# A change to a kernel

A Trainium2 kernel in Tile. Each change is traced through the code before it is run; then its result is given, and at the end why.

## The inputs

From the reference program:

~~~python
kernel_name = 'mk_gnn_preln_d4_gnn_r16_18b6f2'
~~~

The reference program's inputs, by name, type and shape:

~~~text
x: float32 [3125, 128]
src: int32 [100000]
dst: int32 [100000]
edge_attr_16: float32 [100000, 16]
edge_type_8: int32 [100000]
edge_weight: float32 [100000]
L0_gnn_W: float32 [128, 128]
L0_gnn_att_src: float32 [8, 16]
L0_gnn_att_dst: float32 [8, 16]
L0_gnn_bias: float32 [128]
L0_gnn_gamma: float32 [128]
L0_gnn_beta: float32 [128]
L1_gnn_comp1: float32 [8, 8]
L1_gnn_V1: float32 [8, 128, 128]
L1_gnn_bias1: float32 [128]
L1_gnn_comp2: float32 [8, 8]
L1_gnn_V2: float32 [8, 128, 128]
L1_gnn_bias2: float32 [128]
L2_gnn_Wq: float32 [128, 512]
L2_gnn_bq: float32 [512]
L2_gnn_Wk: float32 [128, 512]
L2_gnn_bk: float32 [512]
L2_gnn_Wv: float32 [128, 512]
L2_gnn_bv: float32 [512]
L2_gnn_Wskip: float32 [128, 128]
L2_gnn_bskip: float32 [128]
L2_gnn_Wbeta: float32 [384]
L2_gnn_gn_weight: float32 [128]
L2_gnn_gn_bias: float32 [128]
L2_gnn_gn_mean_scale: float32 [128]
L3_gnn_ee_w1: float32 [16, 128]
L3_gnn_ee_b1: float32 [128]
L3_gnn_ee_g1: float32 [128]
L3_gnn_ee_bb1: float32 [128]
L3_gnn_ee_w2: float32 [128, 128]
L3_gnn_ee_b2: float32 [128]
L3_gnn_mlp_w1: float32 [128, 128]
L3_gnn_mlp_b1: float32 [128]
L3_gnn_mlp_g1: float32 [128]
L3_gnn_mlp_bb1: float32 [128]
L3_gnn_mlp_w2: float32 [128, 128]
L3_gnn_mlp_b2: float32 [128]
L3_gnn_mlp_g2: float32 [128]
L3_gnn_mlp_bb2: float32 [128]
~~~

## The kernel

This version passes the check below.

~~~python
from contextlib import ExitStack
import concourse.bass as bass
import concourse.tile as tile
from concourse import mybir
from concourse._compat import with_exitstack
from concourse.masks import make_identity
F32 = mybir.dt.float32
BF16 = mybir.dt.bfloat16
I32 = mybir.dt.int32
AF = mybir.ActivationFunctionType
OP = mybir.AluOpType
AX = mybir.AxisListType
PSUM = bass.MemoryType.PSUM
DRAM = bass.MemoryType.DRAM
N, B, NB, D = 3125, 125, 25, 128
E, NCK, G = 100000, 800, 8
NG = NCK // G
R, RH = 8, 4
NN = N * N
BIG = 1e30
PIECES = [(i * 500, min(500, N - i * 500)) for i in range(7)]
ROWS = ['L0_gnn_bias', 'L0_gnn_gamma', 'L0_gnn_beta', 'L2_gnn_bskip', 'L2_gnn_gn_weight',
        'L2_gnn_gn_bias', 'L2_gnn_gn_mean_scale', 'L3_gnn_ee_b2']
COLS = ['L1_gnn_bias1', 'L1_gnn_bias2', 'L3_gnn_ee_b1', 'L3_gnn_ee_g1', 'L3_gnn_ee_bb1',
        'L3_gnn_mlp_b1', 'L3_gnn_mlp_g1', 'L3_gnn_mlp_bb1', 'L3_gnn_mlp_b2', 'L3_gnn_mlp_g2',
        'L3_gnn_mlp_bb2']
def ap_of(t, offset, pattern):
    return bass.AP(tensor=t.tensor, offset=t.offset + offset, ap=pattern)
@with_exitstack
def gnn_kernel(ctx: ExitStack, tc: tile.TileContext, a: dict, out: bass.AP, upto=9):
    nc = tc.nc
    V, S, T, Q = nc.vector, nc.scalar, nc.tensor, nc.sync
    const = ctx.enter_context(tc.tile_pool(name="const", bufs=1))
    dram = ctx.enter_context(tc.tile_pool(name="dram", bufs=1, space=DRAM))
    cnt = dram.tile([NN + B, 1], F32, name="cnt")
    wadj = [dram.tile([NN + B, RH], F32, name=f"wadj{i}") for i in range(R // RH)]
    esum = dram.tile([N + B, D], F32, name="esum")
    ident = const.tile([128, 128], F32, name="ident")
    make_identity(nc, ident)
    ones = const.tile([128, 128], F32, name="ones")
    V.memset(ones, 1.0)
    eps5 = const.tile([128, 1], F32, name="eps5")
    V.memset(eps5, 1e-5)
    x = const.tile([B, NB, D], F32, name="x")
    Q.dma_start(x, a['x'].rearrange("(b p) f -> p b f", p=B))
    rows = const.tile([B, len(ROWS), D], F32, name="rows")
    Q.dma_start(rows, ap_of(a['rows'], 0, [[0, B], [D, len(ROWS)], [1, D]]))
    row = {n: rows[:, i, :] for i, n in enumerate(ROWS)}
    cols = const.tile([D, len(COLS)], F32, name="cols")
    Q.dma_start(cols, a['cols'])
    col = {n: cols[:, i:i + 1] for i, n in enumerate(COLS)}
    deg = const.tile([B, NB], F32, name="deg")
    def bcast(v, n=NB):
        return v[:, None, :].to_broadcast([v.shape[0], n, v.shape[1]])
    def scale_shift(p, mean, var, gamma, beta, name):
        sc = p.tile([D, 1], F32, name=name + "_sc")
        S.activation(sc, var, AF.Sqrt, bias=eps5)
        V.reciprocal(sc, sc)
        V.tensor_mul(sc, sc, gamma)
        sh = p.tile([D, 1], F32, name=name + "_sh")
        V.tensor_mul(sh, mean, sc)
        V.tensor_sub(sh, beta, sh)
        return sc, sh
    keep = ExitStack()
    kp = keep.enter_context(tc.tile_pool(name="keep", bufs=1))
    idx_w = kp.tile([B, NCK], I32, name="idx_w")
    vsum = kp.tile([B, NCK, 1 + R], F32, name="vsum")
    with tc.tile_pool(name="g1", bufs=1) as g1, tc.tile_pool(name="g2", bufs=2) as g2:
        src = g1.tile([B, NCK], I32, name="src")
        Q.dma_start(src, a['src_c'])
        dst = g1.tile([B, NCK], I32, name="dst")
        S.dma_start(dst, a['dst_c'])
        typ = g1.tile([B, NCK], I32, name="typ")
        Q.dma_start(typ, a['type_c'])
        wgt = g1.tile([B, NCK], F32, name="wgt")
        S.dma_start(wgt, a['weight_c'])
        ZW, ZR = N, 5
        zero = g1.tile([B, ZW], F32, name="zero")
        V.memset(zero, 0.0)
        def clear(t, width):
            per = NN // B * width
            for i, o in enumerate(range(0, per, ZR * ZW)):
                (Q, S)[i % 2].dma_start(ap_of(t, o, [[per, B], [ZW, ZR], [1, ZW]]),
                                        zero[:, None, :].to_broadcast([B, ZR, ZW]))
            Q.dma_start(ap_of(t, NN * width, [[width, B], [1, width]]), zero[:, :width])
        Q.dma_start(ap_of(esum, 0, [[NB * D, B], [1, N]]), zero)
        S.dma_start(ap_of(esum, N, [[NB * D, B], [1, NB * D - N]]), zero[:, :NB * D - N])
        Q.dma_start(ap_of(esum, N * D, [[D, B], [1, D]]), zero[:, :D])
        clear(cnt, 1)
        def load_attr(q):
            t = g2.tile([128, 4, B], F32, name="attr", bufs=4)
            (Q, S)[q % 2].dma_start(t, a['attr'][:, 4 * q:4 * q + 4, :])
            return t
        w1d = g1.tile([128, G, D], F32, name="w1d")
        V.memset(w1d, 0.0)
        for c in range(G):
            Q.dma_start(w1d[16 * c:16 * (c + 1), c, :], a['L3_gnn_ee_w1'])
        w1n = g1.tile([128, G, D], F32, name="w1n")
        shr = g1.tile([1, G, D], F32, name="shr")
        with tc.tile_pool(name="g_ps0", bufs=4, space=PSUM) as ps0:
            stats = g1.tile([D, NG // 4 * G, 6], F32, name="stats")
            for q in range(NG // 4):
                attr = load_attr(q)
                for c in range(G):
                    u = ps0.tile([D, 4 * B], F32, name="u")
                    T.matmul(u, w1d[:, c, :], attr, start=True, stop=True)
                    V.bn_stats(stats[:, q * G + c, :], u)
            mv = g1.tile([D, 2], F32, name="mv")
            V.bn_aggr(mv, stats.rearrange("p a b -> p (a b)"))
            for t in wadj:
                clear(t, RH)
            mb = g1.tile([D, 1], F32, name="mb")
            V.tensor_add(mb, mv[:, 0:1], col['L3_gnn_ee_b1'])
            sc, sh = scale_shift(g1, mb, mv[:, 1:2], col['L3_gnn_ee_g1'], col['L3_gnn_ee_bb1'], "ee")
            b1s = g1.tile([D, 1], F32, name="b1s")
            V.tensor_mul(b1s, col['L3_gnn_ee_b1'], sc)
            V.tensor_add(sh, sh, b1s)
            pr = ps0.tile([128, 2, D], F32, name="pr", bufs=1)
            T.matmul(pr[:, 0, :], sc.to_broadcast([D, 128]), ident, start=True, stop=True)
            T.matmul(pr[:, 1, :], sh.to_broadcast([D, 128]), ident, start=True, stop=True)
            V.tensor_mul(w1n, w1d, bcast(pr[:, 0, :], G))
            V.tensor_copy(shr, bcast(pr[0:1, 1, :], G))
        trash = g1.tile([B, 2], F32, name="trash")
        nc.gpsimd.iota(trash[:, 0:1], pattern=[[0, 1]], base=NN, channel_multiplier=1,
                       allow_small_or_imprecise_dtypes=True)
        nc.gpsimd.iota(trash[:, 1:2], pattern=[[0, 1]], base=N, channel_multiplier=1,
                       allow_small_or_imprecise_dtypes=True)
        keys = g1.tile([B, 2, NCK], F32, name="keys")
        V.scalar_tensor_tensor(keys[:, 0, :], dst, float(N), src, op0=OP.mult, op1=OP.add)
        V.scalar_tensor_tensor(keys[:, 1, :], src, float(N), dst, op0=OP.mult, op1=OP.add)
        key = [keys[:, 0, :], keys[:, 1, :], dst]
        away = g1.tile([B, 3, NCK], F32, name="away")
        for i, j in ((0, 0), (1, 0), (2, 1)):
            V.tensor_scalar(away[:, i, :], key[i], -1.0, trash[:, j:j + 1], op0=OP.mult, op1=OP.add)
        idx_c = g1.tile([B, NCK], I32, name="idx_c")
        idx_e = g1.tile([B, NCK], I32, name="idx_e")
        V.memset(vsum[:, :, 0:1], 1.0)
        for r in range(R):
            V.scalar_tensor_tensor(vsum[:, :, 1 + r], typ, float(r), wgt, op0=OP.is_equal, op1=OP.mult)
        earlier = g1.tile([B, B], F32, name="earlier")
        V.memset(earlier, 1.0)
        nc.gpsimd.affine_select(earlier, earlier, pattern=[[-1, B]], compare_op=OP.is_gt, fill=0.0,
                                base=0, channel_multiplier=1)
        with tc.tile_pool(name="g_psv", bufs=2, space=PSUM) as psv, \
                tc.tile_pool(name="g_psr", bufs=1, space=PSUM) as psr, \
                tc.tile_pool(name="g_pss", bufs=2, space=PSUM) as pss:
            for g in range(NG):
                if g % 4 == 0:
                    attr = load_attr(g // 4)
                gs = slice(g * G, (g + 1) * G)
                drow = g2.tile([B, G, B], I32, name="drow")
                Q.dma_start(drow, ap_of(a['dst_r'], g * G * B, [[0, B], [1, G * B]]))
                srow = g2.tile([B, G, B], I32, name="srow")
                S.dma_start(srow, ap_of(a['src_r'], g * G * B, [[0, B], [1, G * B]]))
                eqd = g2.tile([B, G, B], F32, name="eqd")
                V.tensor_tensor(eqd, drow, dst[:, gs, None].to_broadcast([B, G, B]), op=OP.is_equal)
                eqk = g2.tile([B, G, B], F32, name="eqk")
                V.tensor_tensor(eqk, srow, src[:, gs, None].to_broadcast([B, G, B]), op=OP.is_equal)
                V.tensor_mul(eqk, eqk, eqd)
                scr = g2.tile([B, G, B], F32, name="scr", bufs=1)
                rep = g2.tile([B, 2, G], F32, name="rep")
                for i, eq in enumerate((eqk, eqd)):
                    V.tensor_mul(scr, eq, bcast(earlier, G))
                    V.tensor_reduce(rep[:, i, :], scr, axis=AX.X, op=OP.add)
                V.tensor_scalar(rep, rep, 1.0, None, op0=OP.min)
                for i, (idx, k) in enumerate(((idx_c, 0), (idx_w, 0), (idx_e, 1))):
                    t = g2.tile([B, G], F32, name="t_idx")
                    V.tensor_mul(t, rep[:, k, :], away[:, i, gs])
                    V.tensor_add(idx[:, gs], t, key[i][:, gs])
                pv = psv.tile([B, G, 1 + R], F32, name="pv")
                for c in range(G):
                    T.matmul(pv[:, c, :], eqk[:, c, :], vsum[:, g * G + c, :], start=True, stop=True)
                V.tensor_copy(vsum[:, gs, :], pv)
                pe = psr.tile([B, 2, 4, D], F32, name="pe")
                for h in range(2):
                    T.matmul(pe[:, h], attr[:, g % 4, :], w1n[:, 4 * h:4 * h + 4, :], start=True, stop=False)
                    T.matmul(pe[:, h], ones[0:1, :B], shr[:, 4 * h:4 * h + 4, :], start=False, stop=True)
                enc = g2.tile([B, G, D], F32, name="enc")
                S.activation(enc, pe.rearrange("p h c d -> p (h c) d"), AF.Relu)
                pq = pss.tile([B, 2, 4, D], F32, name="pq")
                for c in range(G):
                    T.matmul(pq[:, c // 4, c % 4, :], eqd[:, c, :], enc[:, c, :], start=True, stop=True)
                es = g2.tile([B, G, D], F32, name="es")
                S.copy(es, pq.rearrange("p h c d -> p (h c) d"))
                for c in range(G):
                    k = g * G + c
                    nc.gpsimd.indirect_dma_start(
                        out=cnt, out_offset=bass.IndirectOffsetOnAxis(ap=idx_c[:, k:k + 1], axis=0),
                        in_=vsum[:, k, 0:1], in_offset=None, compute_op=OP.add)
                    nc.gpsimd.indirect_dma_start(
                        out=esum, out_offset=bass.IndirectOffsetOnAxis(ap=idx_e[:, k:k + 1], axis=0),
                        in_=es[:, c, :], in_offset=None, compute_op=OP.add)
    for k in range(NCK):
        for i, t in enumerate(wadj):
            nc.gpsimd.indirect_dma_start(
                out=t, out_offset=bass.IndirectOffsetOnAxis(ap=idx_w[:, k:k + 1], axis=0),
                in_=vsum[:, k, 1 + RH * i:1 + RH * (i + 1)], in_offset=None, compute_op=OP.add)
    cnt_rows = ap_of(cnt, 0, [[N, N], [1, N]])
    wadj_rows = [ap_of(t, 0, [[N * RH, N], [RH, N], [1, RH]]) for t in wadj]
    def to_feature_major(dstT, srcN, ps, name):
        for o, w in PIECES:
            p = ps.tile([D, 4, B], F32, name=name)
            for j in range(w // B):
                T.transpose(p[:, j, :], srcN[:, o // B + j, :], ident[:B, :B])
            S.copy(dstT[:, o:o + w], p.rearrange("p a b -> p (a b)")[:, :w])
    def to_node_major(srcT, ps, use):
        for o, w in PIECES:
            p = ps.tile([B, 4, D], F32, name="tn")
            for j in range(w // B):
                T.transpose(p[:, j, :], srcT[:, o + j * B:o + (j + 1) * B], ident)
            use(o // B, w // B, p)
    def layer_norm_relu(pool, ps, name):
        h = pool.tile([B, NB, D], F32, name=name)
        st = pool.tile([B, NB, 6], F32, name=name + "_st")
        mv = pool.tile([B, NB, 2], F32, name=name + "_mv")
        for b in range(NB):
            V.bn_stats(st[:, b, :], x[:, b, :])
            V.bn_aggr(mv[:, b, :], st[:, b, :])
        rs = pool.tile([B, NB], F32, name=name + "_rs")
        S.activation(rs, mv[:, :, 1], AF.Sqrt, bias=eps5[:B])
        V.reciprocal(rs, rs)
        for b in range(NB):
            V.tensor_scalar(h[:, b, :], x[:, b, :], mv[:, b, 0:1], rs[:, b:b + 1], op0=OP.subtract,
                            op1=OP.mult)
        V.tensor_scalar(h, h, 0.0, None, op0=OP.max)
        hT = pool.tile([D, N], F32, name=name + "T")
        to_feature_major(hT, h, ps, "tp")
        return h, hT
    def node_mean(ps, srcN, dst_row):
        p = ps.tile([B, D], F32, name="nm")
        for b in range(NB):
            T.matmul(p, ones[:B, :B], srcN[:, b, :], start=(b == 0), stop=(b == NB - 1))
        V.tensor_scalar(dst_row, p, 1.0 / N, None, op0=OP.mult)
    def attend(pools, b, c_t, p_t, bias, scale, v_of, width):
        work, small, ps_t, ps_o = pools
        S.activation(p_t, p_t, AF.Exp, bias=bias, scale=scale)
        den = small.tile([B, 1], F32, name="den")
        V.scalar_tensor_tensor(p_t, p_t, 1.0, c_t, op0=OP.mult, op1=OP.mult, accum_out=den)
        V.tensor_scalar(den, den, 1e-16, None, op0=OP.add)
        rden = small.tile([B, 1], F32, name="rden")
        V.reciprocal(rden, den)
        return over_sources((work, ps_t, ps_o), p_t, v_of, width), rden
    def over_sources(pools, p_t, v_of, width):
        work, ps_t, ps_o = pools
        pT = work.tile([B, NB, B], F32, name="pT", bufs=2)
        for i, (o, w) in enumerate(PIECES):
            n, k = w // B, o // B
            p = ps_t.tile([B, 4, B], F32, name="ptr")
            for j in range(n):
                T.transpose(p[:, j, :], p_t[:, o + j * B:o + (j + 1) * B], ident[:B, :B])
            if i % 7 == 3:
                V.tensor_copy(pT[:, k:k + n, :], p[:, :n, :])
            else:
                S.copy(pT[:, k:k + n, :], p[:, :n, :])
        po = ps_o.tile([B, D], F32, name="po")
        for k in range(NB):
            T.matmul(po[:, :width], pT[:, k, :], v_of(k), start=(k == 0), stop=(k == NB - 1))
        return po[:, :width]
    def store(t):
        Q.dma_start(out.rearrange("(b p) f -> p b f", p=B), t)
    if upto == 0:
        store(x)
        return
    with tc.tile_pool(name="l0", bufs=1) as l0:
        xl = l0.tile([B, NB, D], F32, name="xl")
        xo = l0.tile([B, NB, D], F32, name="xo")
        adst = l0.tile([B, NB, 8], F32, name="adst")
        xlT = l0.tile([D, N], F32, name="xlT")
        a8 = l0.tile([D, 2, 8], F32, name="a8")
        with tc.tile_pool(name="l0a", bufs=1) as l0a, \
                tc.tile_pool(name="l0a_ps", bufs=2, space=PSUM) as ps:
            h, hT = layer_norm_relu(l0a, ps, "h0")
            V.tensor_add(x, x, h)
            w = l0a.tile([D, D], F32, name="w0")
            Q.dma_start(w, a['L0_gnn_W'])
            att = l0a.tile([D, 2], F32, name="att")
            Q.dma_start(att, a['att'])
            V.tensor_copy(a8, att[:, :, None].to_broadcast([D, 2, 8]))
            nc.gpsimd.affine_select(a8, a8, pattern=[[0, 2], [-16, 8]], compare_op=OP.is_ge, fill=0.0,
                                    base=0, channel_multiplier=1)
            nc.gpsimd.affine_select(a8, a8, pattern=[[0, 2], [16, 8]], compare_op=OP.is_ge, fill=0.0,
                                    base=15, channel_multiplier=-1)
            for o, wd in PIECES:
                p = ps.tile([D, 500], F32, name="pxT")
                T.matmul(p[:, :wd], w, hT[:, o:o + wd], start=True, stop=True)
                S.copy(xlT[:, o:o + wd], p[:, :wd])
                n = wd // B
                p = ps.tile([B, 4, D], F32, name="pxl")
                for j in range(n):
                    T.matmul(p[:, j, :], hT[:, o + j * B:o + (j + 1) * B], w, start=True, stop=True)
                V.tensor_copy(xl[:, o // B:o // B + n, :], p[:, :n, :])
            p = ps.tile([B, NB, 8], F32, name="pad")
            for b in range(NB):
                T.matmul(p[:, b, :], xlT[:, b * B:(b + 1) * B], a8[:, 1, :], start=True, stop=True)
            V.tensor_copy(adst, p)
        with tc.tile_pool(name="l0w", bufs=2) as work, tc.tile_pool(name="l0s", bufs=4) as small, \
                tc.tile_pool(name="l0_pt", bufs=3, space=PSUM) as ps_t, \
                tc.tile_pool(name="l0_po", bufs=2, space=PSUM) as ps_o, \
                tc.tile_pool(name="l0_pa", bufs=2, space=PSUM) as ps_a:
            for heads in ((0, 1, 2), (3, 4, 5), (6, 7)):
                asb = work.tile([B, 3, N], F32, name="asb", bufs=1)
                for i, hd in enumerate(heads):
                    for o, wd in PIECES:
                        p = ps_a.tile([B, 500], F32, name="pa")
                        T.matmul(p[:, :wd], a8[:, 0, hd:hd + 1].to_broadcast([D, B]),
                                 xlT[:, o:o + wd], start=True, stop=True)
                        S.copy(asb[:, i, o:o + wd], p[:, :wd])
                for b in range(NB):
                    c_t = work.tile([B, N], F32, name="c_t")
                    Q.dma_start(c_t, cnt_rows[b * B:(b + 1) * B, :])
                    if heads[0] == 0:
                        V.tensor_reduce(deg[:, b:b + 1], c_t, axis=AX.X, op=OP.add)
                    neg = work.tile([B, N], BF16, name="neg", bufs=1)
                    V.tensor_scalar(neg, c_t, 0.0, -BIG, op0=OP.is_equal, op1=OP.mult)
                    for i, hd in enumerate(heads):
                        p_t = work.tile([B, N], F32, name="p_t")
                        S.activation(p_t, asb[:, i, :], AF.Identity, bias=adst[:, b, hd:hd + 1])
                        V.scalar_tensor_tensor(p_t, p_t, 0.2, p_t, op0=OP.mult, op1=OP.max)
                        m = small.tile([B, 1], F32, name="m")
                        V.tensor_tensor_reduce(p_t, p_t, neg, scale=1.0, scalar=-3e38, op0=OP.add,
                                               op1=OP.max, accum_out=m)
                        V.tensor_scalar(m, m, -1.0, None, op0=OP.mult)
                        po, rden = attend((work, small, ps_t, ps_o), b, c_t, p_t, m, 1.0,
                                          lambda k: xl[:, k, 16 * hd:16 * hd + 16], 16)
                        V.tensor_scalar(xo[:, b, 16 * hd:16 * hd + 16], po, rden, None, op0=OP.mult)
        with tc.tile_pool(name="l0b", bufs=1) as l0b, \
                tc.tile_pool(name="l0b_ps", bufs=2, space=PSUM) as ps:
            sq = l0b.tile([B, NB, D], F32, name="sq")
            mean = l0b.tile([B, D], F32, name="mean")
            sc = l0b.tile([B, D], F32, name="sc")
            V.tensor_add(xo, xo, bcast(row['L0_gnn_bias']))
            node_mean(ps, xo, mean)
            V.tensor_sub(xo, xo, bcast(mean))
            S.activation(sq, xo, AF.Square)
            node_mean(ps, sq, sc)
            S.activation(sc, sc, AF.Sqrt, bias=eps5[:B])
            V.reciprocal(sc, sc)
            V.tensor_mul(sc, sc, row['L0_gnn_gamma'])
            V.tensor_mul(xo, xo, bcast(sc))
            V.tensor_add(xo, xo, bcast(row['L0_gnn_beta']))
            V.scalar_tensor_tensor(x, xo, 0.0, x, op0=OP.max, op1=OP.add)
    if upto == 1:
        store(x)
        keep.close()
        return
    keep.close()
    with tc.tile_pool(name="l1", bufs=1) as l1:
        hT = l1.tile([D, N], F32, name="h1T")
        with tc.tile_pool(name="l1a", bufs=1) as l1a, \
                tc.tile_pool(name="l1a_ps", bufs=2, space=PSUM) as ps:
            _, t_ = layer_norm_relu(l1a, ps, "h1")
            S.copy(hT, t_)
        comp = l1.tile([D, 2, R * R], F32, name="comp")
        Q.dma_start(comp, ap_of(a['comp'], 0, [[0, D], [1, 2 * R * R]]))
        with tc.tile_pool(name="l1w", bufs=1) as wp, tc.tile_pool(name="l1t", bufs=6) as tp, \
                tc.tile_pool(name="l1_ph", bufs=2, space=PSUM) as ps_h, \
                tc.tile_pool(name="l1_po", bufs=2, space=PSUM) as ps_o, \
                tc.tile_pool(name="l1_tn", bufs=2, space=PSUM) as ps_n:
            for li in range(2):
                vb = wp.tile([D, R, D], F32, name="vb")
                Q.dma_start(vb, a[f'L1_gnn_V{li + 1}'].rearrange("b i o -> i b o"))
                wr = wp.tile([D, R, D], F32, name="wr")
                for r in range(R):
                    for b in range(R):
                        cf = comp[:, li, r * R + b:r * R + b + 1]
                        if b == 0:
                            V.tensor_scalar(wr[:, r, :], vb[:, b, :], cf, None, op0=OP.mult)
                        else:
                            V.scalar_tensor_tensor(wr[:, r, :], vb[:, b, :], cf, wr[:, r, :],
                                                   op0=OP.mult, op1=OP.add)
                hr = wp.tile([B, NB, R, D], F32, name="hr")
                for b in range(NB):
                    for i in range(2):
                        p = ps_h.tile([B, 4, D], F32, name="ph")
                        T.matmul(p, hT[:, b * B:(b + 1) * B], wr[:, 4 * i:4 * i + 4, :], start=True,
                                 stop=True)
                        if i:
                            V.tensor_copy(hr[:, b, 4 * i:4 * i + 4, :], p)
                        else:
                            S.copy(hr[:, b, 4 * i:4 * i + 4, :], p)
                for o, w in PIECES:
                    po = ps_o.tile([D, 500], F32, name="po1")
                    for b in range(NB):
                        for i, t in enumerate(wadj_rows):
                            at = tp.tile([B, 500, RH], F32, name="at")
                            (Q, S)[i].dma_start(at[:, :w, :], t[b * B:(b + 1) * B, o:o + w, :])
                            for r in range(RH):
                                T.matmul(po[:, :w], hr[:, b, RH * i + r, :], at[:, :w, r],
                                         start=(b == 0 and i == 0 and r == 0),
                                         stop=(b == NB - 1 and i == 1 and r == RH - 1))
                    S.activation(hT[:, o:o + w], po[:, :w], AF.Identity if li else AF.Relu,
                                 bias=col[f'L1_gnn_bias{li + 1}'])
            def add(b, n, p):
                V.tensor_add(x[:, b:b + n, :], x[:, b:b + n, :], p[:, :n, :])
            to_node_major(hT, ps_n, add)
    if upto == 2:
        store(x)
        return
    with tc.tile_pool(name="l2", bufs=1) as l2:
        with tc.tile_pool(name="l2_ps", bufs=1, space=PSUM) as ps:
            h, hT = layer_norm_relu(l2, ps, "h2")
        acc = l2.tile([B, NB, D], F32, name="acc")
        ww = l2.tile([D, 3, 512], F32, name="ww")
        for i, n in enumerate("qkv"):
            Q.dma_start(ww[:, i, :], a[f'L2_gnn_W{n}'])
        bqk = l2.tile([D, 2, 4], F32, name="bqk")
        Q.dma_start(bqk, a['bqk'])
        bv = l2.tile([B, 512], F32, name="bv")
        Q.dma_start(bv, ap_of(a['L2_gnn_bv'], 0, [[0, B], [1, 512]]))
        scale = 1.0 / 128 ** 0.5
        with tc.tile_pool(name="l2h", bufs=1) as hp, tc.tile_pool(name="l2w", bufs=2) as work, \
                tc.tile_pool(name="l2s", bufs=4) as small, \
                tc.tile_pool(name="l2_pq", bufs=2, space=PSUM) as ps_q, \
                tc.tile_pool(name="l2_pt", bufs=2, space=PSUM) as ps_t, \
                tc.tile_pool(name="l2_po", bufs=2, space=PSUM) as ps_o:
            for hd in range(4):
                hs = slice(hd * D, (hd + 1) * D)
                qkT = hp.tile([D, 2, N], F32, name="qkT")
                vn = hp.tile([B, NB, D], F32, name="vn")
                for o, w in PIECES:
                    p = ps_q.tile([D, 2, 512], F32, name="pq2")
                    for i in range(2):
                        T.matmul(p[:, i, :w], ww[:, i, hs], hT[:, o:o + w], start=True, stop=True)
                        S.activation(qkT[:, i, o:o + w], p[:, i, :w], AF.Identity, bias=bqk[:, i, hd:hd + 1])
                    n = w // B
                    p = ps_t.tile([B, 4, D], F32, name="ptr")
                    for j in range(n):
                        T.matmul(p[:, j, :], hT[:, o + j * B:o + (j + 1) * B], ww[:, 2, hs], start=True,
                                 stop=True)
                    V.tensor_tensor(vn[:, o // B:o // B + n, :], p[:, :n, :], bcast(bv[:, hs], n), op=OP.add)
                for b in range(NB):
                    c_t = work.tile([B, N], F32, name="c_t")
                    Q.dma_start(c_t, cnt_rows[b * B:(b + 1) * B, :])
                    neg = work.tile([B, N], BF16, name="neg", bufs=1)
                    V.tensor_scalar(neg, c_t, 0.0, -BIG, op0=OP.is_equal, op1=OP.mult)
                    p_t = work.tile([B, N], F32, name="p_t")
                    m4 = small.tile([B, 4], F32, name="m4")
                    for i, o in enumerate(range(0, N, 1000)):
                        w = min(1000, N - o)
                        sub = [(o + j, min(500, w - j)) for j in range(0, w, 500)]
                        p = ps_q.tile([D, 2, 512], F32, name="pq2")
                        for j, (oo, wd) in enumerate(sub):
                            T.matmul(p[:B, j, :wd], qkT[:, 0, b * B:(b + 1) * B], qkT[:, 1, oo:oo + wd],
                                     start=True, stop=True)
                        n, wd = len(sub), sub[0][1]
                        V.tensor_tensor_reduce(
                            p_t[:, o:o + w].rearrange("p (a b) -> p a b", a=n), p[:B, :n, :wd],
                            neg[:, o:o + w].rearrange("p (a b) -> p a b", a=n), scale=1.0, scalar=-3e38,
                            op0=OP.add, op1=OP.max, accum_out=m4[:, i:i + 1])
                    m = small.tile([B, 1], F32, name="m")
                    V.tensor_reduce(m, m4, axis=AX.X, op=OP.max)
                    V.tensor_scalar(m, m, -scale, None, op0=OP.mult)
                    po, rden = attend((work, small, ps_t, ps_o), b, c_t, p_t, m, scale,
                                      lambda k: vn[:, k, :], D)
                    V.tensor_scalar(rden, rden, 0.25, None, op0=OP.mult)
                    if hd == 0:
                        V.tensor_scalar(acc[:, b, :], po, rden, None, op0=OP.mult)
                    else:
                        V.scalar_tensor_tensor(acc[:, b, :], po, rden, acc[:, b, :], op0=OP.mult, op1=OP.add)
        with tc.tile_pool(name="l2b", bufs=1) as l2b, \
                tc.tile_pool(name="l2b_ps", bufs=2, space=PSUM) as ps:
            wsk = l2b.tile([D, D], F32, name="wsk")
            Q.dma_start(wsk, a['L2_gnn_Wskip'])
            wb = l2b.tile([B, 3, D], F32, name="wb")
            Q.dma_start(wb, ap_of(a['L2_gnn_Wbeta'], 0, [[0, B], [D, 3], [1, D]]))
            skip = l2b.tile([B, NB, D], F32, name="skip")
            for o, w in PIECES:
                n = w // B
                p = ps.tile([B, 4, D], F32, name="psk")
                for j in range(n):
                    T.matmul(p[:, j, :], hT[:, o + j * B:o + (j + 1) * B], wsk, start=True, stop=True)
                V.tensor_tensor(skip[:, o // B:o // B + n, :], p[:, :n, :], bcast(row['L2_gnn_bskip'], n),
                                op=OP.add)
            diff = l2b.tile([B, NB, D], F32, name="diff")
            V.tensor_sub(diff, acc, skip)
            t0 = l2b.tile([B, NB, D], F32, name="t0")
            t1 = l2b.tile([B, NB, D], F32, name="t1")
            V.tensor_mul(t0, acc, bcast(wb[:, 0, :]))
            V.tensor_mul(t1, skip, bcast(wb[:, 1, :]))
            V.tensor_add(t0, t0, t1)
            V.tensor_mul(t1, diff, bcast(wb[:, 2, :]))
            V.tensor_add(t0, t0, t1)
            gate = l2b.tile([B, NB], F32, name="gate")
            V.tensor_reduce(gate, t0, axis=AX.X, op=OP.add)
            S.activation(gate, gate, AF.Sigmoid)
            one_less = l2b.tile([B, NB], F32, name="one_less")
            V.tensor_scalar(one_less, gate, -1.0, 1.0, op0=OP.mult, op1=OP.add)
            V.tensor_mul(t0, skip, gate[:, :, None].to_broadcast([B, NB, D]))
            V.tensor_mul(t1, acc, one_less[:, :, None].to_broadcast([B, NB, D]))
            V.tensor_add(t0, t0, t1)
            mean = l2b.tile([B, D], F32, name="mean2")
            node_mean(ps, t0, mean)
            V.tensor_mul(mean, mean, row['L2_gnn_gn_mean_scale'])
            V.tensor_sub(t0, t0, bcast(mean))
            S.activation(t1, t0, AF.Square)
            sc = l2b.tile([B, D], F32, name="sc2")
            node_mean(ps, t1, sc)
            S.activation(sc, sc, AF.Sqrt, bias=eps5[:B])
            V.reciprocal(sc, sc)
            V.tensor_mul(sc, sc, row['L2_gnn_gn_weight'])
            V.tensor_mul(t0, t0, bcast(sc))
            V.tensor_add(t0, t0, bcast(row['L2_gnn_gn_bias']))
            S.activation(t0, t0, AF.Gelu)
            V.tensor_add(t0, t0, h)
            V.tensor_add(x, x, t0)
    if upto == 3:
        store(x)
        return
    with tc.tile_pool(name="l3", bufs=1) as l3:
        h3 = l3.tile([B, NB, D], F32, name="hk3")
        zT = l3.tile([D, N], F32, name="zT")
        with tc.tile_pool(name="l3a", bufs=1) as l3a, \
                tc.tile_pool(name="l3a_ps", bufs=2, space=PSUM) as ps:
            h, _ = layer_norm_relu(l3a, ps, "h3")
            r_t = l3a.tile([B, NB, D], F32, name="r_t")
            Q.dma_start(r_t, ap_of(esum, 0, [[D, B], [B * D, NB], [1, D]]))
            rT = l3a.tile([D, N], F32, name="rT")
            to_feature_major(rT, r_t, ps, "tp")
            w2 = l3a.tile([D, D], F32, name="w2")
            Q.dma_start(w2, a['L3_gnn_ee_w2'])
            for b in range(NB):
                V.scalar_tensor_tensor(h3[:, b, :], row['L3_gnn_ee_b2'], deg[:, b:b + 1], h[:, b, :],
                                       op0=OP.mult, op1=OP.add)
            for o, w in PIECES:
                n, k = w // B, o // B
                p = ps.tile([B, 4, D], F32, name="pe2")
                for j in range(n):
                    T.matmul(p[:, j, :], rT[:, o + j * B:o + (j + 1) * B], w2, start=True, stop=True)
                V.tensor_add(h3[:, k:k + n, :], h3[:, k:k + n, :], p[:, :n, :])
        with tc.tile_pool(name="l3z", bufs=1) as l3z, tc.tile_pool(name="l3w", bufs=2) as work, \
                tc.tile_pool(name="l3_pt", bufs=3, space=PSUM) as ps_t, \
                tc.tile_pool(name="l3_po", bufs=2, space=PSUM) as ps_o:
            z = l3z.tile([B, NB, D], F32, name="z")
            for b in range(NB):
                c_t = work.tile([B, N], F32, name="c_t")
                Q.dma_start(c_t, cnt_rows[b * B:(b + 1) * B, :])
                po = over_sources((work, ps_t, ps_o), c_t, lambda k: h3[:, k, :], D)
                V.tensor_add(z[:, b, :], h3[:, b, :], po)
            to_feature_major(zT, z, ps_t, "ptz")
        with tc.tile_pool(name="l3b", bufs=1) as l3b, \
                tc.tile_pool(name="l3b_ps", bufs=3, space=PSUM) as ps:
            for i in (1, 2):
                w = l3b.tile([D, D], F32, name=f"mw{i}")
                Q.dma_start(w, a[f'L3_gnn_mlp_w{i}'])
                u = l3b.tile([D, N], F32, name=f"u{i}")
                st = l3b.tile([D, len(PIECES), 6], F32, name=f"st{i}")
                for k, (o, wd) in enumerate(PIECES):
                    p = ps.tile([D, 500], F32, name="pm")
                    T.matmul(p[:, :wd], w, zT[:, o:o + wd], start=True, stop=True)
                    S.activation(u[:, o:o + wd], p[:, :wd], AF.Identity, bias=col[f'L3_gnn_mlp_b{i}'])
                    V.bn_stats(st[:, k, :], u[:, o:o + wd])
                mv = l3b.tile([D, 2], F32, name=f"mv{i}")
                V.bn_aggr(mv, st.rearrange("p a b -> p (a b)"))
                sc, sh = scale_shift(l3b, mv[:, 0:1], mv[:, 1:2], col[f'L3_gnn_mlp_g{i}'],
                                     col[f'L3_gnn_mlp_bb{i}'], f"m{i}")
                S.activation(zT, u, AF.Relu, bias=sh, scale=sc)
            def add_store(b, n, p):
                V.tensor_add(x[:, b:b + n, :], x[:, b:b + n, :], p[:, :n, :])
                Q.dma_start(out.rearrange("(b p) f -> p b f", p=B)[:, b:b + n, :], x[:, b:b + n, :])
            to_node_major(zT, ps, add_store)
def layout(v):
    import numpy as np
    v = {k: np.asarray(u) for k, u in v.items()}
    own = ['x', 'L0_gnn_W', 'L1_gnn_V1', 'L1_gnn_V2', 'L2_gnn_Wq', 'L2_gnn_Wk', 'L2_gnn_Wv', 'L2_gnn_bv',
           'L2_gnn_Wskip', 'L2_gnn_Wbeta', 'L3_gnn_ee_w1', 'L3_gnn_ee_w2', 'L3_gnn_mlp_w1', 'L3_gnn_mlp_w2']
    a = {n: v[n] for n in own}
    for n, k in (('src', 'src'), ('dst', 'dst'), ('type', 'edge_type_8'), ('weight', 'edge_weight')):
        a[n + '_c'] = v[k].reshape(B, NCK)
    for n in ('src', 'dst'):
        a[n + '_r'] = v[n].reshape(B, NCK).T
    a['attr'] = v['edge_attr_16'].reshape(B, NG, G, 16).transpose(2, 3, 1, 0).reshape(128, NG, B)
    a['rows'] = np.stack([v[n] for n in ROWS])
    a['cols'] = np.stack([v[n] for n in COLS], axis=1)
    a['att'] = np.stack([v['L0_gnn_att_src'].reshape(-1), v['L0_gnn_att_dst'].reshape(-1)], axis=1)
    a['comp'] = np.stack([v['L1_gnn_comp1'], v['L1_gnn_comp2']])
    a['bqk'] = np.stack([v['L2_gnn_bq'].reshape(4, D).T, v['L2_gnn_bk'].reshape(4, D).T], axis=1)
    return {n: np.ascontiguousarray(u) for n, u in a.items()}
def kernel(**inputs):
    import concourse.bacc as _bacc
    from concourse.bass_utils import run_bass_kernel_spmd as _run
    nc = _bacc.Bacc("TRN2", target_bir_lowering=False, num_devices=1)
    arrays, aps = {}, {}
    for name, u in layout(inputs).items():
        arrays[f"in_{name}"] = u
        aps[name] = nc.dram_tensor(f"in_{name}", u.shape, mybir.dt.from_np(u.dtype), kind="ExternalInput").ap()
    out = nc.dram_tensor("out_0", (N, D), F32, kind="ExternalOutput").ap()
    with tile.TileContext(nc) as tc:
        gnn_kernel(tc, aps, out, **UPTO)
    r = _run(nc, [arrays], core_ids=[0])
    return r.results[0]["out_0"]
UPTO = {}
~~~

## The check

Each version is built for the chip and then run in the instruction-level simulator with its race detector on. The run must end, and the outputs must be finite and agree with the reference within bounds. A version can fail by a data race, a semaphore race, a deadlock, NaN or inf, wrong values, a read of memory that it has not written, or a refusal by the build. The simulator fills memory that was never written with NaN and refuses most reads of bytes that still belong to an earlier tile. Tile gives a tile its slot at its first write; tiles of one tag take their slots in the order in which the code first writes them, while other ready work may be reordered; a deadlock over slots is found when the kernel is built.

## Change 1, to the kernel above

~~~diff
--- before.py
+++ after.py
@@ -50,6 +50,14 @@
     Q.dma_start(cols, a['cols'])
     col = {n: cols[:, i:i + 1] for i, n in enumerate(COLS)}
     deg = const.tile([B, NB], F32, name="deg")
+    a8 = const.tile([D, 2, 8], F32, name="a8")
+    att = const.tile([D, 2], F32, name="att")
+    Q.dma_start(att, a['att'])
+    V.tensor_copy(a8, att[:, :, None].to_broadcast([D, 2, 8]))
+    nc.gpsimd.affine_select(a8, a8, pattern=[[0, 2], [-16, 8]], compare_op=OP.is_ge, fill=0.0,
+                            base=0, channel_multiplier=1)
+    nc.gpsimd.affine_select(a8, a8, pattern=[[0, 2], [16, 8]], compare_op=OP.is_ge, fill=0.0,
+                            base=15, channel_multiplier=-1)
     def bcast(v, n=NB):
         return v[:, None, :].to_broadcast([v.shape[0], n, v.shape[1]])
     def scale_shift(p, mean, var, gamma, beta, name):
@@ -79,14 +87,17 @@
         V.memset(zero, 0.0)
         def clear(t, width):
             per = NN // B * width
+            Q.dma_start(ap_of(t, NN * width, [[width, B], [1, width]]), zero[:, :width])
             for i, o in enumerate(range(0, per, ZR * ZW)):
                 (Q, S)[i % 2].dma_start(ap_of(t, o, [[per, B], [ZW, ZR], [1, ZW]]),
                                         zero[:, None, :].to_broadcast([B, ZR, ZW]))
-            Q.dma_start(ap_of(t, NN * width, [[width, B], [1, width]]), zero[:, :width])
+                yield
         Q.dma_start(ap_of(esum, 0, [[NB * D, B], [1, N]]), zero)
         S.dma_start(ap_of(esum, N, [[NB * D, B], [1, NB * D - N]]), zero[:, :NB * D - N])
         Q.dma_start(ap_of(esum, N * D, [[D, B], [1, D]]), zero[:, :D])
-        clear(cnt, 1)
+        for _ in clear(cnt, 1):
+            pass
+        later = (_ for t in wadj for _ in clear(t, RH))
         def load_attr(q):
             t = g2.tile([128, 4, B], F32, name="attr", bufs=4)
             (Q, S)[q % 2].dma_start(t, a['attr'][:, 4 * q:4 * q + 4, :])
@@ -107,8 +118,6 @@
                     V.bn_stats(stats[:, q * G + c, :], u)
             mv = g1.tile([D, 2], F32, name="mv")
             V.bn_aggr(mv, stats.rearrange("p a b -> p (a b)"))
-            for t in wadj:
-                clear(t, RH)
             mb = g1.tile([D, 1], F32, name="mb")
             V.tensor_add(mb, mv[:, 0:1], col['L3_gnn_ee_b1'])
             sc, sh = scale_shift(g1, mb, mv[:, 1:2], col['L3_gnn_ee_g1'], col['L3_gnn_ee_bb1'], "ee")
@@ -152,6 +161,7 @@
                 Q.dma_start(drow, ap_of(a['dst_r'], g * G * B, [[0, B], [1, G * B]]))
                 srow = g2.tile([B, G, B], I32, name="srow")
                 S.dma_start(srow, ap_of(a['src_r'], g * G * B, [[0, B], [1, G * B]]))
+                next(later, None)
                 eqd = g2.tile([B, G, B], F32, name="eqd")
                 V.tensor_tensor(eqd, drow, dst[:, gs, None].to_broadcast([B, G, B]), op=OP.is_equal)
                 eqk = g2.tile([B, G, B], F32, name="eqk")
@@ -231,7 +241,7 @@
         for b in range(NB):
             T.matmul(p, ones[:B, :B], srcN[:, b, :], start=(b == 0), stop=(b == NB - 1))
         V.tensor_scalar(dst_row, p, 1.0 / N, None, op0=OP.mult)
-    def attend(pools, b, c_t, p_t, bias, scale, v_of, width):
+    def attend(pools, c_t, p_t, bias, scale, v_of, width):
         work, small, ps_t, ps_o = pools
         S.activation(p_t, p_t, AF.Exp, bias=bias, scale=scale)
         den = small.tile([B, 1], F32, name="den")
@@ -266,20 +276,12 @@
         xo = l0.tile([B, NB, D], F32, name="xo")
         adst = l0.tile([B, NB, 8], F32, name="adst")
         xlT = l0.tile([D, N], F32, name="xlT")
-        a8 = l0.tile([D, 2, 8], F32, name="a8")
         with tc.tile_pool(name="l0a", bufs=1) as l0a, \
                 tc.tile_pool(name="l0a_ps", bufs=2, space=PSUM) as ps:
             h, hT = layer_norm_relu(l0a, ps, "h0")
             V.tensor_add(x, x, h)
             w = l0a.tile([D, D], F32, name="w0")
             Q.dma_start(w, a['L0_gnn_W'])
-            att = l0a.tile([D, 2], F32, name="att")
-            Q.dma_start(att, a['att'])
-            V.tensor_copy(a8, att[:, :, None].to_broadcast([D, 2, 8]))
-            nc.gpsimd.affine_select(a8, a8, pattern=[[0, 2], [-16, 8]], compare_op=OP.is_ge, fill=0.0,
-                                    base=0, channel_multiplier=1)
-            nc.gpsimd.affine_select(a8, a8, pattern=[[0, 2], [16, 8]], compare_op=OP.is_ge, fill=0.0,
-                                    base=15, channel_multiplier=-1)
             for o, wd in PIECES:
                 p = ps.tile([D, 500], F32, name="pxT")
                 T.matmul(p[:, :wd], w, hT[:, o:o + wd], start=True, stop=True)
@@ -297,8 +299,13 @@
                 tc.tile_pool(name="l0_pt", bufs=3, space=PSUM) as ps_t, \
                 tc.tile_pool(name="l0_po", bufs=2, space=PSUM) as ps_o, \
                 tc.tile_pool(name="l0_pa", bufs=2, space=PSUM) as ps_a:
-            for heads in ((0, 1, 2), (3, 4, 5), (6, 7)):
-                asb = work.tile([B, 3, N], F32, name="asb", bufs=1)
+            def finish(b, hd, c_t, p_t, m):
+                po, rden = attend((work, small, ps_t, ps_o), c_t, p_t, m, 1.0,
+                                  lambda k: xl[:, k, 16 * hd:16 * hd + 16], 16)
+                V.tensor_scalar(xo[:, b, 16 * hd:16 * hd + 16], po, rden, None, op0=OP.mult)
+            behind = None
+            for heads in ((0, 1), (2, 3), (4, 5), (6, 7)):
+                asb = work.tile([B, 2, N], F32, name="asb", bufs=1)
                 for i, hd in enumerate(heads):
                     for o, wd in PIECES:
                         p = ps_a.tile([B, 500], F32, name="pa")
@@ -313,16 +320,17 @@
                     neg = work.tile([B, N], BF16, name="neg", bufs=1)
                     V.tensor_scalar(neg, c_t, 0.0, -BIG, op0=OP.is_equal, op1=OP.mult)
                     for i, hd in enumerate(heads):
-                        p_t = work.tile([B, N], F32, name="p_t")
+                        p_t = work.tile([B, N], F32, name="p_t", bufs=3)
                         S.activation(p_t, asb[:, i, :], AF.Identity, bias=adst[:, b, hd:hd + 1])
                         V.scalar_tensor_tensor(p_t, p_t, 0.2, p_t, op0=OP.mult, op1=OP.max)
                         m = small.tile([B, 1], F32, name="m")
                         V.tensor_tensor_reduce(p_t, p_t, neg, scale=1.0, scalar=-3e38, op0=OP.add,
                                                op1=OP.max, accum_out=m)
                         V.tensor_scalar(m, m, -1.0, None, op0=OP.mult)
-                        po, rden = attend((work, small, ps_t, ps_o), b, c_t, p_t, m, 1.0,
-                                          lambda k: xl[:, k, 16 * hd:16 * hd + 16], 16)
-                        V.tensor_scalar(xo[:, b, 16 * hd:16 * hd + 16], po, rden, None, op0=OP.mult)
+                        if behind:
+                            finish(*behind)
+                        behind = b, hd, c_t, p_t, m
+            finish(*behind)
         with tc.tile_pool(name="l0b", bufs=1) as l0b, \
                 tc.tile_pool(name="l0b_ps", bufs=2, space=PSUM) as ps:
             sq = l0b.tile([B, NB, D], F32, name="sq")
@@ -413,7 +421,19 @@
                 tc.tile_pool(name="l2_pq", bufs=2, space=PSUM) as ps_q, \
                 tc.tile_pool(name="l2_pt", bufs=2, space=PSUM) as ps_t, \
                 tc.tile_pool(name="l2_po", bufs=2, space=PSUM) as ps_o:
+            def finish(b, hd, vn, c_t, p_t, m):
+                po, rden = attend((work, small, ps_t, ps_o), c_t, p_t, m, scale,
+                                  lambda k: vn[:, k, :], D)
+                V.tensor_scalar(rden, rden, 0.25, None, op0=OP.mult)
+                if hd == 0:
+                    V.tensor_scalar(acc[:, b, :], po, rden, None, op0=OP.mult)
+                else:
+                    V.scalar_tensor_tensor(acc[:, b, :], po, rden, acc[:, b, :], op0=OP.mult, op1=OP.add)
+            behind = None
             for hd in range(4):
+                if behind:
+                    finish(*behind)
+                    behind = None
                 hs = slice(hd * D, (hd + 1) * D)
                 qkT = hp.tile([D, 2, N], F32, name="qkT")
                 vn = hp.tile([B, NB, D], F32, name="vn")
@@ -450,13 +470,10 @@
                     m = small.tile([B, 1], F32, name="m")
                     V.tensor_reduce(m, m4, axis=AX.X, op=OP.max)
                     V.tensor_scalar(m, m, -scale, None, op0=OP.mult)
-                    po, rden = attend((work, small, ps_t, ps_o), b, c_t, p_t, m, scale,
-                                      lambda k: vn[:, k, :], D)
-                    V.tensor_scalar(rden, rden, 0.25, None, op0=OP.mult)
-                    if hd == 0:
-                        V.tensor_scalar(acc[:, b, :], po, rden, None, op0=OP.mult)
-                    else:
-                        V.scalar_tensor_tensor(acc[:, b, :], po, rden, acc[:, b, :], op0=OP.mult, op1=OP.add)
+                    if behind:
+                        finish(*behind)
+                    behind = b, hd, vn, c_t, p_t, m
+            finish(*behind)
         with tc.tile_pool(name="l2b", bufs=1) as l2b, \
                 tc.tile_pool(name="l2b_ps", bufs=2, space=PSUM) as ps:
             wsk = l2b.tile([D, D], F32, name="wsk")
~~~

### Trace

1. Hunks in order.
 - Const: `a8` [128,2,8] and `att` [128,2] become tiles of `const`, with one DMA, one copy and two `affine_select`.
 - `clear` becomes a generator. It writes the trash rows first and yields after each chunk.
 - `clear(cnt, 1)` is drained by a loop; `later` chains the clears of both `wadj` tiles.
 - The old `wadj` clear is removed from the statistics block; `next(later, None)` enters the `g` loop.
 - `attend` loses parameter `b`.
 - L0 loses its local `a8`/`att`. Heads are grouped by two, `asb` is [B,2,N], `p_t` has `bufs=3`, and each head's `attend` runs one head late through `behind`.
 - L2 delays each block's `attend` by one block, with a flush at the head of each `hd`.

2. Are `a8` and `att` written before they are read? `Q.dma_start(att, a['att'])` fills all 128 × 2 values, `V.tensor_copy(a8, ...)` writes all 16 columns, and the two selects work in place on SBUF, which GpSimd may access. The later readers are `a8[:, 1, :]` and `a8[:, 0, hd:hd + 1]`, both far below. The name `a` is still the dict, and nothing rebinds `a8`. The select patterns are unchanged: partition p keeps column h where p-16h>=0 and 15+16h-p>=0. The GpSimd neighbour ahead is `make_identity`, which works on another tile; the second select reads what the first wrote on the same partitions, and Tile orders the pair through its tracking. The content is right.

3. Does the generator clear everything for `cnt`? With width 1, per = 9765625/125 = 78125 and each chunk is 5·3125 = 15625, so o = 0, 15625, ..., 62500: five chunks. `for _ in clear(cnt, 1): pass` drives all five, and the trash DMA before them covers NN..NN+124. The first `indirect_dma_start` onto `cnt` is traced much later, so the accumulate depends on all six writes.

4. Are both `wadj` fully cleared in 100 calls? With width 4, per = 312500, giving 20 chunks per tile.
 - g=0: the trash rows of wadj0 plus o=0.
 - g=10: o=156250.
 - g=19: o=296875, ending exactly at 312500.
 - g=20: the first generator resumes, ends, and the second starts: trash rows of wadj1 plus o=0.
 - g=39: the last chunk of wadj1.
 - g=40 resumes and returns None through the default, and so on to g=99.

 Each chunk is issued before its yield, so none is lost. The lazy body uses `zero`, `Q`, `S`, `RH` and `NN`, none of which is rebound in between. `zero` lives in `g1`, which is open throughout the `g` loop, and the pool's later tenants wait on its readers.

5. Can a scatter into `wadj` overtake a clear? The scatters `for k in range(NCK)` stand after the whole `g` loop in the text, so Tile records write-after-write edges on the same DRAM tile. The Trainium skill's DMA page says that an accumulating DMA beside another write of the same bytes loses data unless a semaphore orders them. Here the dependency is traced in the right direction, because all 40 clears precede the first scatter. Among the clears, partition b covers b·312500+o to +15625, and the chunks and trash rows are disjoint, so their changed order is harmless.

6. Do the added DMAs on Q and S block anything? For their data they wait only for the memset of `zero`, which was traced long before. `drow` and `srow` of the same trip are traced ahead of them. No tile slot is taken. No wait cycle arises.

7. L0 heads: (0,1),(2,3),(4,5),(6,7) cover eight heads. `heads[0] == 0` still holds for one group only, so `deg` gets 25 columns once. `asb[:, i, ...]` uses i = 0 and 1, within [B,2,N].

8. L0 slots by hand.
 - b=0, hd=0: p_t#0 and c_t#0 are written; behind=(0,0).
 - b=0, hd=1: p_t#1 is written, then finish(#0) releases it.
 - b=1, hd=0: c_t#1 and p_t#2 are written, then finish(b=0, hd=1) reads c_t#0 and p_t#1.
 - b=2: c_t#2 needs c_t#0's slot, whose last reader has already been traced.

 At most two `c_t` are live against 2 bufs and two `p_t` against 3. `m` has 4 bufs with two live. At a group change, behind holds b=24's `c_t` and `p_t`; the new `asb` (one slot) waits only for the last `AF.Identity` read, which precedes it, since finish does not read `asb`. `neg` is read only by the reduce, before the delay. The text order is itself a valid slot schedule, so no cycle appears.

9. Are the right operands bound? `finish(b, hd, c_t, p_t, m)` takes them as parameters, and its lambda uses its own `hd` immediately. `attend`'s new signature matches both callers; L3 calls `over_sources` directly. Each output goes to `xo[:, b, 16*hd:16*hd+16]`. The closing `finish(*behind)` sits at the level of `for heads`, inside the pools' `with`, and covers b=24, hd=7. Thus `xo` is complete before the bias add.

10. L2: b=0 writes c_t, p_t, m and sets behind. b=1 writes the second c_t and p_t, then finish(0). b=2 takes the released slots; two live in two bufs. PSUM use inside the block finishes each `pq2` before finish takes `ptr` and `po`: 4+2+2 banks, unchanged. At hd=1, finish(24) is traced before the new `qkT` and `vn` (one slot each), so the old `vn` is read in time. `hd == 0` inside finish tests the delayed head's own value, so `acc[:, b, :]` is first set, then accumulated. The last flush is inside the pools.

11. Space in L0, in bytes per partition with 32-byte rounding.
 - const 512+512+32+12800+4096+64+128+64+32 = 18240.
 - keep 3200+28800 = 32000.
 - l0 12800+12800+800+12512 = 38912.
 - work: asb 25024, c_t 25024, neg 6272, p_t 37536, pT 25024 = 118880.
 - small 3·4·32 = 384.

 The total is 208416 against about 208 KiB, leaving about 4,400. Before, `asb`+`p_t` came to 37504+25024 = 62528; now they are 62560. Growth is about 64 bytes. L0 PSUM stays 3+2+2 banks. L1 adds only 96 bytes to about 190 KB, and L2 is about 185 KB. It fits.

12. Weighing: no fault was found. The riskiest new access is finish's late read of `c_t` after the next block's `c_t` is loaded; it is closed by two slots and by `finish(*behind)` standing before the next load. Next is the lazy clearing of `wadj`, closed by 40 chunks against NG = 100. The small remaining doubt is the tight L0 space. The forecast is a pass.

Verdict before the run: it passes the check (chance of passing: 94 in 100).

### Result

The version passed the check.

## Why change 1 passed

A near version deadlocked:

~~~text
DeadlockException: Deadlock detected!
Tile vn_40022 (needed by I-40033, InstTensorTensor from kernel.py::447) is waiting for a slot of tag 'vn' (without tag= or offset=, a tile's tag is its name) of pool 'l2h' (bufs=1); all of that tag's slots are held by vn_37570.
Tile ptr_40050 (needed by I-40051, InstMatmult from kernel.py::445) is waiting for a slot of tag 'ptr' (without tag= or offset=, a tile's tag is its name) of pool 'l2_pt' (bufs=2); all of that tag's slots are held by ptr_40028, ptr_40039.
[cut]
~~~

From that version to this one:

~~~diff
--- before.py
+++ after.py
@@ -432,4 +432,7 @@
             behind = None
             for hd in range(4):
+                if behind:
+                    finish(*behind)
+                    behind = None
                 hs = slice(hd * D, (hd + 1) * D)
                 qkT = hp.tile([D, 2, N], F32, name="qkT")
~~~

The delayed L2 `attend` breaks most easily at the change of head, since `vn` has one slot in `l2h` and the last block's `finish` still reads the old head's `vn`. The lines `if behind:` / `finish(*behind)` / `behind = None` at the top of `for hd in range(4)` trace that last read before the new `vn` is first written. The one slot can then be released.

Without them, `finish` for b=24 of the old head is traced only in block b=0 of the next head, after its prologue. The message shows the prologue stuck: `vn_40022` waits for the slot held by `vn_37570`. `ptr_40050` waits because both slots of `ptr` are held by `ptr_40028` and `ptr_40039`. Likely those two are value projections, whose evacuation by `V.tensor_tensor(vn[...], p[:, :n, :], ...)` needs the new `vn`. The old `vn` stays held by matmuls of the `finish` that comes later in the code and itself needs `ptr` slots for its transposes. The rest of the message is cut.

The rule is Tile's slot rule: tiles of one tag are first written in code order, as the check says, and a slot frees only after the last use of the tile that holds it, here the last read of the old `vn`. The build found the cycle, so that version gave no program.

The trace in hindsight. The forecast was right. Step 10 decided it: at hd=1 `finish(24)` is traced before the new `qkT` and `vn`, one slot each. The recount agrees: L0 space 208416 bytes with about 4,400 left, 20 chunks for each `wadj` tile, and eight PSUM banks in L2. Step 12 ranks the late read of `c_t` as the riskiest access, while the near version broke at `vn`, which step 10 had already closed. The pass settles the doubt about the tight L0 space and the 40 lazily issued chunks in the simulator; a run on the chip was not run. No step rested on left-out lines.

To carry over. When the consumer of a block is delayed by one trip, check at each outer loop boundary that the pending consumer is traced before the first write of any one-slot tile it still reads, here `vn`.
